# Start-of-kernel credits for the output-bank and output-store semaphores in a raw-Bass cross-attention kernel

A Trainium2 kernel in raw Bass, reviewed for correctness before it was run.

## The reference

~~~python
import numpy as np
import jax
import jax.numpy as jnp
def _softmax(x, axis=-1):
    return jax.nn.softmax(x, axis=axis)
def _gelu(x):
    return jax.nn.gelu(x, approximate=True)
def _silu(x):
    return jax.nn.silu(x)
def _sigmoid(x):
    return jax.nn.sigmoid(x)
def _layernorm(x, axis=-1, eps=1e-05):
    m = jnp.mean(x, axis=axis, keepdims=True)
    v = jnp.var(x, axis=axis, keepdims=True)
    return (x - m) / jnp.sqrt(v + eps)
def _scatter_add(tgt, idx, src, axis=0):
    return tgt.at[idx].add(src)
def _segment_sum(src, seg, n):
    return jax.ops.segment_sum(src, seg, n)
kernel_name = 'mk_xattn_seq_d1_seqx_r4_bcb896'
def setup_inputs(seed: int=0):
    np.random.seed(seed)
    _w = jnp.asarray
    def _rec_inputs():
        import jax
        import jax.numpy as jnp
        _rk = jax.random.key(seed)
        x = -0.0009896 + 1 * jax.random.normal(jax.random.fold_in(_rk, 1), (8, 256, 256), jnp.float32)
        _lenS = 256 - jax.random.randint(jax.random.fold_in(_rk, 7), (8,), 0, max(1, 256 // 4) + 1, jnp.int32)
        _lenS2 = 256 - jax.random.randint(jax.random.fold_in(_rk, 8), (8,), 0, max(1, 256 // 4) + 1, jnp.int32)
        _ctx_768P = jax.random.normal(jax.random.fold_in(_rk, 11), (8, 16, 192), jnp.float32)
        _ctx_768c = jax.random.dirichlet(jax.random.fold_in(_rk, 511), 0.3 * jnp.ones((16,), jnp.float32), (8, 256))
        _ctx_768t = jnp.einsum('bsk,bkd->bsd', _ctx_768c, _ctx_768P)
        _ctx_768t = _ctx_768t * jax.lax.rsqrt(jnp.mean(jnp.square(_ctx_768t)) + 1e-12) * 0.953939
        ctx_768 = 0.00095986 + 0.999812 * (_ctx_768t + 0.3 * jax.random.normal(jax.random.fold_in(_rk, 611), (8, 256, 192), jnp.float32))
        _validS = jnp.arange(256)[None, :] < _lenS[:, None]
        _validS2 = jnp.arange(256)[None, :] < _lenS2[:, None]
        _causal = jnp.tril(jnp.ones((256, 256), dtype=bool))
        mask_BxS2_if1 = jnp.where(jnp.ones((8, 256), dtype=bool), 1, 0).astype(jnp.int32)
        return (x, ctx_768, mask_BxS2_if1)
    x, ctx_768, mask_BxS2_if1 = _rec_inputs()
    def _L0_xattn_setup():
        import jax, jax.numpy as jnp
        import numpy as np
        import math
        H = 8
        D = 256
        D_I = 256
        D_L = 192
        EPS = 1e-05
        key = jax.random.key(seed)
        ks = jax.random.split(key, 8)
        B, NQ, NK = (8, 196, 128)
        img_embed = jax.random.normal(ks[0], (B, NQ, D_I), dtype=jnp.float32)
        sent_embed = jax.random.normal(ks[1], (B, NK, D_L), dtype=jnp.float32)
        atten_mask = jnp.ones((B, NK), dtype=jnp.int32)
        Wq = jax.random.normal(ks[2], (D_I, H * D), dtype=jnp.float32) * (1.0 / math.sqrt(D_I))
        Wk = jax.random.normal(ks[3], (D_L, H * D), dtype=jnp.float32) * (1.0 / math.sqrt(D_L))
        Wv = jax.random.normal(ks[4], (D_L, H * D), dtype=jnp.float32) * (1.0 / math.sqrt(D_L))
        Wo = jax.random.normal(ks[5], (H * D, D_I), dtype=jnp.float32) * (1.0 / math.sqrt(H * D))
        gamma = jnp.ones((D_I,), dtype=jnp.float32)
        beta = jnp.zeros((D_I,), dtype=jnp.float32)
        return {'img_embed': img_embed, 'sent_embed': sent_embed, 'atten_mask': atten_mask, 'Wq': Wq, 'Wk': Wk, 'Wv': Wv, 'Wo': Wo, 'gamma': gamma, 'beta': beta}
    _L0_xattn_all = _L0_xattn_setup()
    _L0_xattn_in = {k: v for k, v in _L0_xattn_all.items() if k in ('Wq', 'Wk', 'Wv', 'Wo', 'gamma', 'beta')}
    del _L0_xattn_all
    return {'x': x, 'ctx_768': ctx_768, 'mask_BxS2_if1': mask_BxS2_if1, 'L0_xattn_Wq': _L0_xattn_in['Wq'], 'L0_xattn_Wk': _L0_xattn_in['Wk'], 'L0_xattn_Wv': _L0_xattn_in['Wv'], 'L0_xattn_Wo': _L0_xattn_in['Wo'], 'L0_xattn_gamma': _L0_xattn_in['gamma'], 'L0_xattn_beta': _L0_xattn_in['beta']}
def reference(x, ctx_768, mask_BxS2_if1, L0_xattn_Wq, L0_xattn_Wk, L0_xattn_Wv, L0_xattn_Wo, L0_xattn_gamma, L0_xattn_beta):
    import jax
    import jax.numpy as jnp
    def _L0_xattn_ref(img_embed, sent_embed, atten_mask, Wq, Wk, Wv, Wo, gamma, beta):
        import jax, jax.numpy as jnp
        import numpy as np
        import math
        H = 8
        D = 256
        D_I = 256
        D_L = 192
        EPS = 1e-05
        B = img_embed.shape[0]
        Q = (img_embed @ Wq).reshape(B, -1, H, D).transpose(0, 2, 1, 3)
        K = (sent_embed @ Wk).reshape(B, -1, H, D).transpose(0, 2, 1, 3)
        V = (sent_embed @ Wv).reshape(B, -1, H, D).transpose(0, 2, 1, 3)
        score = jnp.einsum('bhqd,bhkd->bhqk', Q, K) / math.sqrt(D)
        mask = (atten_mask != 0)[:, None, None, :]
        score = jnp.where(mask, score, -jnp.inf)
        attn = jax.nn.softmax(score, axis=-1)
        ctx = jnp.einsum('bhqk,bhkd->bqhd', attn, V).reshape(B, -1, H * D)
        out = ctx @ Wo + img_embed
        mu = jnp.mean(out, axis=-1, keepdims=True)
        var = jnp.var(out, axis=-1, keepdims=True)
        return (out - mu) * jax.lax.rsqrt(var + EPS) * gamma + beta
    x = _L0_xattn_ref(x, ctx_768, mask_BxS2_if1, L0_xattn_Wq, L0_xattn_Wk, L0_xattn_Wv, L0_xattn_Wo, L0_xattn_gamma, L0_xattn_beta)
    return x
_drawn_inputs = setup_inputs
def setup_inputs(seed=0):
    import zlib
    import numpy as np
    out = dict(_drawn_inputs(seed))
    spreads = {'L0_xattn_gamma': (1.0, 0.2), 'L0_xattn_beta': (0.0, 0.1)}
    factors = {}
    for name, (base, spread) in spreads.items():
        noise = np.random.default_rng([zlib.crc32(name.encode()), seed]).standard_normal(out[name].shape)
        drawn = base * np.exp(spread * noise) if base else spread * noise
        out[name] = jnp.asarray(drawn.astype(out[name].dtype))
    for name, factor in factors.items():
        out[name] = (out[name] * factor).astype(out[name].dtype)
    return out
~~~

## The kernel before

This version passed the check below.

~~~python
from contextlib import ExitStack
import numpy as np
import concourse.bass as bass
from concourse import mybir
F32 = mybir.dt.float32
F32R = mybir.dt.float32r
I32 = mybir.dt.int32
ALU = mybir.AluOpType
ACT = mybir.ActivationFunctionType
P = 128
B = 8
S = 256
KV = 256
H = 8
D = 256
DI = 256
DL = 192
EPS = 1e-5
SCALE = 1.0 / D ** 0.5
UP = DL - P
PAIRS = H // 2
STEPS = B * PAIRS
QT = S // P
KT = KV // P
IT = DI // P
DT = D // P
PW = 2 * P + 2 * UP
MASKED = -3.0e38
def attention_kernel(nc, xT, x, ctxT, ctx, mask, wqT, wkT, wvT, wo, gamma, beta, out):
    es = ExitStack()
    with es:
        def sb(name, shape, dt=F32):
            return es.enter_context(nc.sbuf_tensor(name, shape, dt))
        def bank(name, shape):
            return es.enter_context(nc.psum_tensor(name, shape, F32))
        def sem(name):
            return es.enter_context(nc.semaphore(name))
        wq_raw = sb("wq_raw", [P, H * DT, DI])
        wk_raw = sb("wk_raw", [P, H * DT, DL])
        wv_raw = sb("wv_raw", [P, H * DT, DL])
        wo_raw = sb("wo_raw", [P, H * DT, DI])
        A_hi = sb("A_hi", [P, IT, PAIRS * PW], F32R)
        A_lo = sb("A_lo", [P, IT, PAIRS * PW], F32R)
        CL_hi = sb("CL_hi", [P, H, DI], F32R)
        CL_lo = sb("CL_lo", [P, H, DI], F32R)
        CU_hi = sb("CU_hi", [P, PAIRS, DI], F32R)
        CU_lo = sb("CU_lo", [P, PAIRS, DI], F32R)
        gamma_sb = sb("gamma_sb", [P, DI])
        beta_sb = sb("beta_sb", [P, DI])
        ident = sb("ident", [P, P])
        eps_col = sb("eps_col", [P, QT])
        power_col = sb("power_col", [P, QT])
        xT_raw = sb("xT_raw", [P, IT, S])
        xT_hi = sb("xT_hi", [P, IT, S], F32R)
        xT_lo = sb("xT_lo", [P, IT, S], F32R)
        ctxT_raw = sb("ctxT_raw", [P, 2, KV])
        ctxT_hi = sb("ctxT_hi", [P, 2, KV], F32R)
        ctxT_lo = sb("ctxT_lo", [P, 2, KV], F32R)
        ctx_raw = sb("ctx_raw", [P, KT, DL])
        ctxL_hi = sb("ctxL_hi", [P, KT, P], F32R)
        ctxL_lo = sb("ctxL_lo", [P, KT, P], F32R)
        ctxU_hi = sb("ctxU_hi", [P, KT, 3 * UP], F32R)
        ctxU_lo = sb("ctxU_lo", [P, KT, 3 * UP], F32R)
        mask_raw = sb("mask_raw", [P, KV], I32)
        mask_low = sb("mask_low", [P, KV])
        mask_bias = sb("mask_bias", [P, KV])
        x_res = sb("x_res", [P, QT, DI])
        gL_hi = sb("gL_hi", [P, 2, S], F32R)
        gL_lo = sb("gL_lo", [P, 2, S], F32R)
        gU = sb("gU", [P, 2, S], F32R)
        neg_scores = sb("neg_scores", [P, 2 * QT, KV])
        neg_max = sb("neg_max", [P, 2 * QT])
        probs = sb("probs", [P, 2 * QT, KV])
        row_sum = sb("row_sum", [P, 2 * QT])
        inv_sum = sb("inv_sum", [P, 2 * QT])
        pT_hi = sb("pT_hi", [P, KT, 2, S], F32R)
        pT_lo = sb("pT_lo", [P, KT, 2, S], F32R)
        tL_hi = sb("tL_hi", [P, 2, S], F32R)
        tL_lo = sb("tL_lo", [P, 2, S], F32R)
        tU_hi = sb("tU_hi", [P, S], F32R)
        tU_lo = sb("tU_lo", [P, S], F32R)
        y = sb("y", [P, QT, DI])
        y_scaled = sb("y_scaled", [P, QT, DI])
        y_out = sb("y_out", [P, QT, DI])
        stats = sb("stats", [P, QT, 6])
        mean_var = sb("mean_var", [P, QT, 2])
        var_eps = sb("var_eps", [P, QT])
        rstd = sb("rstd", [P, QT])
        score_bank = [bank("score_bank0", [P, QT, KV]), bank("score_bank1", [P, QT, KV])]
        pT_bank = [bank("pT_bank0", [P, KT, S]), bank("pT_bank1", [P, KT, S])]
        tL_bank = bank("tL_bank", [P, 2, S])
        tU_bank = bank("tU_bank", [P, 2, S])
        gL_bank = bank("gL_bank", [P, 2, S])
        out_bank = bank("out_bank", [P, QT, DI])
        gU_bank = score_bank[1]
        fold_banks = [pT_bank[0], pT_bank[1], tL_bank, tU_bank]
        q_weights_in = [sem(f"q_weights_in{j}") for j in range(PAIRS)]
        o_weights_in = [sem(f"o_weights_in{j}") for j in range(PAIRS)]
        affine_in = sem("affine_in")
        xT_in = sem("xT_in")
        ctxT_in = sem("ctxT_in")
        ctx_in = sem("ctx_in")
        mask_in = sem("mask_in")
        x_res_in = sem("x_res_in")
        out_stored = sem("out_stored")
        constants = sem("constants")
        pads_zeroed = sem("pads_zeroed")
        A_product = sem("A_product")
        A_hi_done = sem("A_hi_done")
        A_split = sem("A_split")
        C_product = sem("C_product")
        C_hi_done = sem("C_hi_done")
        C_split = sem("C_split")
        xT_hi_done = sem("xT_hi_done")
        xT_split = sem("xT_split")
        ctxT_hi_done = sem("ctxT_hi_done")
        ctxT_split = sem("ctxT_split")
        ctx_hi_done = sem("ctx_hi_done")
        ctx_split = sem("ctx_split")
        mask_lowered = sem("mask_lowered")
        mask_ready = sem("mask_ready")
        g_product = sem("g_product")
        g_hi_done = sem("g_hi_done")
        g_split = sem("g_split")
        scores_done = sem("scores_done")
        max_done = sem("max_done")
        exp_done = sem("exp_done")
        inv_done = sem("inv_done")
        probs_done = sem("probs_done")
        pT_done = sem("pT_done")
        pT_hi_done = sem("pT_hi_done")
        pT_split = sem("pT_split")
        t_product = sem("t_product")
        t_hi_done = sem("t_hi_done")
        t_split = sem("t_split")
        out_product = sem("out_product")
        y_done = sem("y_done")
        stats_done = sem("stats_done")
        mean_done = sem("mean_done")
        var_eps_done = sem("var_eps_done")
        rstd_done = sem("rstd_done")
        y_scaled_done = sem("y_scaled_done")
        y_out_done = sem("y_out_done")
        waits_passed = sem("waits_passed")
        block = es.enter_context(nc.Block())
        def batch_of(src, b):
            if isinstance(b, int):
                return src[b]
            return src[bass.ds(b, 1)].rearrange("o p a c -> p (o a) c")
        @block.sync
        def _(sp):
            def load_xT(b):
                sp.dma_start(xT_raw[:], batch_of(xT, b)).then_inc(xT_in, 16)
            def load_ctxT(b):
                sp.dma_start(ctxT_raw[:], batch_of(ctxT, b)).then_inc(ctxT_in, 16)
            def load_ctx(b):
                sp.dma_start(ctx_raw[:], batch_of(ctx, b)).then_inc(ctx_in, 16)
            def load_x_res(b):
                sp.dma_start(x_res[:], batch_of(x, b)).then_inc(x_res_in, 16)
            def load_mask(b):
                src = mask[b:b + 1] if isinstance(b, int) else mask[bass.ds(b, 1)]
                sp.dma_start(mask_raw[:], src.broadcast_to((P, KV))).then_inc(mask_in, 16)
            def store_out(b):
                sp.wait_ge(y_out_done, QT * b + QT)
                sp.dma_start(batch_of(out, b), y_out[:]).then_inc(out_stored, 16)
            per = 2 * DT
            for j in range(PAIRS):
                tiles = slice(j * per, (j + 1) * per)
                sp.dma_start(wk_raw[:, tiles], wkT[:, tiles]).then_inc(q_weights_in[j], 16)
                sp.dma_start(wq_raw[:, tiles], wqT[:, tiles]).then_inc(q_weights_in[j], 16)
                if j == 0:
                    load_xT(0)
            load_ctxT(0)
            load_mask(0)
            load_ctx(0)
            for j in range(PAIRS):
                tiles = slice(j * per, (j + 1) * per)
                sp.dma_start(wv_raw[:, tiles], wvT[:, tiles]).then_inc(o_weights_in[j], 16)
                sp.dma_start(wo_raw[:, tiles], wo[:, tiles]).then_inc(o_weights_in[j], 16)
            load_x_res(0)
            sp.dma_start(gamma_sb[:], gamma.broadcast_to((P, DI))).then_inc(affine_in, 16)
            sp.dma_start(beta_sb[:], beta.broadcast_to((P, DI))).then_inc(affine_in, 16)
            with sp.Fori(0, B - 1) as b:
                sp.wait_ge(xT_split, b + 1)
                load_xT(b + 1)
                sp.wait_ge(ctxT_split, b + 1)
                load_ctxT(b + 1)
                sp.wait_ge(mask_lowered, b + 1)
                load_mask(b + 1)
                sp.wait_ge(ctx_split, 2 * b + 2)
                load_ctx(b + 1)
                sp.wait_ge(y_done, b + 1)
                load_x_res(b + 1)
                store_out(b)
            store_out(B - 1)
            sp.wait_ge(out_stored, 16 * B)
        @block.tensor
        def _(pe):
            def split_products(into, pairs, first=True, last=True, shared=False):
                for n, (stationary, moving) in enumerate(pairs):
                    ins = nc.tensor.matmul(into, stationary, moving, start=first and n == 0,
                                           stop=last and n == len(pairs) - 1, skip_group_check=shared)
                return ins
            def fold_A(h):
                if h % 2 == 0:
                    pe.wait_ge(q_weights_in[h // 2], 32)
                if h >= len(fold_banks):
                    pe.wait_ge(A_split, 2 * (h - len(fold_banks)) + 2)
                dst = fold_banks[h % len(fold_banks)][:].rearrange("p a c -> p (a c)")
                for i in range(IT):
                    for d in range(DT):
                        ins = nc.tensor.matmul(dst[:, i * DL:(i + 1) * DL],
                                               wq_raw[:, h * DT + d, i * P:(i + 1) * P],
                                               wk_raw[:, h * DT + d, :], start=d == 0, stop=d == DT - 1)
                ins.then_inc(A_product, 1)
            def fold_C(j):
                pe.wait_ge(o_weights_in[j], 32)
                if j == 0:
                    pe.wait_ge(A_split, 2 * H)
                if j >= 2:
                    pe.wait_ge(C_split, 2 * (j - 2) + 2)
                lower, upper = fold_banks[2 * (j % 2)], fold_banks[2 * (j % 2) + 1]
                for hh in range(2):
                    h = 2 * j + hh
                    for d in range(DT):
                        ins = nc.tensor.matmul(lower[:, hh, :], wv_raw[:, h * DT + d, 0:P],
                                               wo_raw[:, h * DT + d, :], start=d == 0, stop=d == DT - 1)
                ins.then_inc(C_product, 1)
                for hh in range(2):
                    h = 2 * j + hh
                    for d in range(DT):
                        ins = nc.tensor.matmul(upper[hh * UP:(hh + 1) * UP, 0, :],
                                               wv_raw[:, h * DT + d, P:DL],
                                               wo_raw[:, h * DT + d, :], start=d == 0, stop=d == DT - 1)
                ins.then_inc(C_product, 1)
            def query_products(t, j, b):
                if j == 0:
                    pe.wait_ge(xT_split, b + 1)
                col = j * PW
                def tile(into, at):
                    pairs = []
                    for i in range(IT):
                        hi, lo = A_hi[:, i, at:at + P], A_lo[:, i, at:at + P]
                        pairs += [(hi, xT_hi[:, i, :]), (hi, xT_lo[:, i, :]), (lo, xT_hi[:, i, :])]
                    return split_products(into, pairs)
                tile(gL_bank[:, 0, :], col)
                tile(gL_bank[:, 1, :], col + P).then_inc(g_product, 1)
                if not (isinstance(t, int) and t == 0):
                    pe.wait_ge(max_done, 4 * t)
                tile(gU_bank[:, 0, :], col + 2 * P).then_inc(g_product, 1)
            def scores(t, j, b):
                if j == 0:
                    pe.wait_ge(ctxT_split, b + 1)
                for hh in range(2):
                    pe.wait_ge(g_split, 3 * t + 2 + hh)
                    for q in range(QT):
                        rows = slice(q * P, (q + 1) * P)
                        hi, lo, up = gL_hi[:, hh, rows], gL_lo[:, hh, rows], gU[:, hh, rows]
                        ins = split_products(score_bank[hh][:, q, :],
                                             [(hi, ctxT_hi[:, 0, :]), (hi, ctxT_lo[:, 0, :]), (lo, ctxT_hi[:, 0, :]),
                                              (up, ctxT_hi[:, 1, :]), (up, ctxT_lo[:, 1, :])])
                    ins.then_inc(scores_done, 1)
            def transposes(t):
                for hh in range(2):
                    pe.wait_ge(probs_done, 2 * t + 1 + hh)
                    for k in range(KT):
                        for q in range(QT):
                            ins = nc.tensor.transpose(pT_bank[hh][:, k, q * P:(q + 1) * P],
                                                      probs[:, hh * QT + q, k * P:(k + 1) * P], ident[:])
                    ins.then_inc(pT_done, 1)
            def context_products(t, j, b):
                if j == 0:
                    pe.wait_ge(ctx_split, 2 * b + 2)
                pe.wait_ge(pT_split, 2 * t + 2)
                pairs = []
                for k in range(KT):
                    hi, lo = ctxL_hi[:, k, :], ctxL_lo[:, k, :]
                    pairs += [(hi, pT_hi[:, k]), (hi, pT_lo[:, k]), (lo, pT_hi[:, k])]
                split_products(tL_bank[:], pairs).then_inc(t_product, 1)
                pairs = []
                for hh in range(2):
                    cols = slice(UP, 3 * UP) if hh == 0 else slice(0, 2 * UP)
                    for k in range(KT):
                        hi, lo = ctxU_hi[:, k, cols], ctxU_lo[:, k, cols]
                        pairs += [(hi, pT_hi[:, k, hh]), (hi, pT_lo[:, k, hh]), (lo, pT_hi[:, k, hh])]
                split_products(tU_bank[:, 0, :], pairs).then_inc(t_product, 1)
            def output_products(t, j, b):
                if j == 0 and not (isinstance(b, int) and b == 0):
                    pe.wait_ge(y_done, b)
                pe.wait_ge(t_split, 2 * t + 2)
                for q in range(QT):
                    rows = slice(q * P, (q + 1) * P)
                    pairs = []
                    for hh in range(2):
                        hi, lo, h = tL_hi[:, hh, rows], tL_lo[:, hh, rows], 2 * j + hh
                        pairs += [(hi, CL_hi[:, h]), (hi, CL_lo[:, h]), (lo, CL_hi[:, h])]
                    hi, lo = tU_hi[:, rows], tU_lo[:, rows]
                    pairs += [(hi, CU_hi[:, j]), (hi, CU_lo[:, j]), (lo, CU_hi[:, j])]
                    ins = split_products(out_bank[:, q, :], pairs, first=j == 0 and q == 0,
                                         last=j == PAIRS - 1, shared=True)
                ins.then_inc(out_product, 1)
            def step(t, j, b, before=True, after=True):
                jb, bb = (j - 1) % PAIRS, b - 1 if j == 0 else b
                ja, ba = (j + 1) % PAIRS, b + 1 if j == PAIRS - 1 else b
                if before:
                    transposes(t - 1)
                scores(t, j, b)
                if before:
                    context_products(t - 1, jb, bb)
                if after:
                    query_products(t + 1, ja, ba)
                if before:
                    output_products(t - 1, jb, bb)
            for h in range(H):
                fold_A(h)
            pe.wait_ge(A_split, 2 * H)
            query_products(0, 0, 0)
            step(0, 0, 0, before=False)
            for j in range(PAIRS):
                fold_C(j)
            pe.wait_ge(constants, 3)
            pe.wait_ge(C_split, 2 * PAIRS)
            with pe.Fori(0, B - 1) as b:
                for j in range(1, PAIRS):
                    step(PAIRS * b + j, j, b)
                step(PAIRS * b + PAIRS, 0, b + 1)
            for j in range(1, PAIRS):
                step(STEPS - PAIRS + j, j, B - 1, after=j < PAIRS - 1)
            transposes(STEPS - 1)
            context_products(STEPS - 1, PAIRS - 1, B - 1)
            output_products(STEPS - 1, PAIRS - 1, B - 1)
        @block.scalar
        def _(act):
            def hi_part(dst, src):
                return nc.scalar.activation(dst, src, ACT.Copy)
            def A_hi_part(h):
                act.wait_ge(A_product, h + 1)
                src = fold_banks[h % len(fold_banks)][:].rearrange("p a c -> p (a c)")[:, 0:IT * DL] \
                    .rearrange("p (i f) -> p i f", i=IT)
                low = (h // 2) * PW + (h % 2) * P
                up = (h // 2) * PW + 2 * P + (h % 2) * UP
                hi_part(A_hi[:, :, low:low + P], src[:, :, 0:P]).then_inc(A_hi_done, 1)
                hi_part(A_hi[:, :, up:up + UP], src[:, :, P:DL]).then_inc(A_hi_done, 1)
            def C_hi_part(j):
                lower, upper = fold_banks[2 * (j % 2)], fold_banks[2 * (j % 2) + 1]
                act.wait_ge(C_product, 2 * j + 1)
                hi_part(CL_hi[:, 2 * j:2 * j + 2, :], lower[:]).then_inc(C_hi_done, 1)
                act.wait_ge(C_product, 2 * j + 2)
                hi_part(CU_hi[:, j, :], upper[:, 0, :]).then_inc(C_hi_done, 1)
            def xT_hi_part(b):
                act.wait_ge(xT_in, 16 * b + 16)
                hi_part(xT_hi[:], xT_raw[:]).then_inc(xT_hi_done, 1)
            def ctxT_hi_part(b):
                act.wait_ge(ctxT_in, 16 * b + 16)
                hi_part(ctxT_hi[:], ctxT_raw[:]).then_inc(ctxT_hi_done, 1)
            def ctx_hi_part(b):
                act.wait_ge(ctx_in, 16 * b + 16)
                hi_part(ctxL_hi[:], ctx_raw[:, :, 0:P]).then_inc(ctx_hi_done, 1)
                hi_part(ctxU_hi[:, :, UP:2 * UP], ctx_raw[:, :, P:DL]).then_inc(ctx_hi_done, 1)
            def g_hi_part(t):
                act.wait_ge(g_product, 2 * t + 1)
                hi_part(gL_hi[:], gL_bank[:]).then_inc(g_hi_done, 1)
                act.wait_ge(g_product, 2 * t + 2)
                hi_part(gU[0:UP, 0, :], gU_bank[0:UP, 0, :]).then_inc(g_hi_done, 1)
                hi_part(gU[UP:P, 1, :], gU_bank[UP:P, 0, :]).then_inc(g_hi_done, 1)
            def exponentials(t):
                for n in range(2 * QT):
                    act.wait_ge(max_done, 4 * t + 1 + n)
                    nc.scalar.activation(probs[:, n, :], neg_scores[:, n, :], ACT.Exp,
                                         bias=neg_max[:, n:n + 1], scale=-1.0,
                                         accum_out=row_sum[:, n:n + 1]).then_inc(exp_done, 1)
            def pT_hi_part(t):
                for hh in range(2):
                    act.wait_ge(pT_done, 2 * t + 1 + hh)
                    hi_part(pT_hi[:, :, hh, :], pT_bank[hh][:]).then_inc(pT_hi_done, 1)
            def t_hi_part(t):
                act.wait_ge(t_product, 2 * t + 1)
                hi_part(tL_hi[:], tL_bank[:]).then_inc(t_hi_done, 1)
                act.wait_ge(t_product, 2 * t + 2)
                hi_part(tU_hi[:], tU_bank[:, 0, :]).then_inc(t_hi_done, 1)
            def step(t, j, b, before=True, after=True):
                if before:
                    pT_hi_part(t - 1)
                if j == PAIRS - 1 and after:
                    xT_hi_part(b + 1)
                exponentials(t)
                if before:
                    t_hi_part(t - 1)
                if j == PAIRS - 1 and after:
                    ctxT_hi_part(b + 1)
                if j == 0 and before:
                    ctx_hi_part(b)
                if after:
                    g_hi_part(t + 1)
            for h in range(H):
                A_hi_part(h)
            xT_hi_part(0)
            g_hi_part(0)
            ctxT_hi_part(0)
            step(0, 0, 0, before=False)
            ctx_hi_part(0)
            for j in range(PAIRS):
                C_hi_part(j)
            with act.Fori(0, B - 1) as b:
                for j in range(1, PAIRS):
                    step(PAIRS * b + j, j, b)
                step(PAIRS * b + PAIRS, 0, b + 1)
            for j in range(1, PAIRS):
                step(STEPS - PAIRS + j, j, B - 1, after=j < PAIRS - 1)
            pT_hi_part(STEPS - 1)
            t_hi_part(STEPS - 1)
        @block.vector
        def _(dve):
            def waited():
                dve.sem_inc(waits_passed, 1)
            def lo_part(dst, whole, hi):
                return nc.vector.tensor_tensor(dst, whole, hi.bitcast(F32), ALU.subtract)
            def A_lo_part(h):
                src = fold_banks[h % len(fold_banks)][:].rearrange("p a c -> p (a c)")[:, 0:IT * DL] \
                    .rearrange("p (i f) -> p i f", i=IT)
                low = (h // 2) * PW + (h % 2) * P
                up = (h // 2) * PW + 2 * P + (h % 2) * UP
                dve.wait_ge(A_hi_done, 2 * h + 2)
                lo_part(A_lo[:, :, low:low + P], src[:, :, 0:P], A_hi[:, :, low:low + P]).then_inc(A_split, 1)
                lo_part(A_lo[:, :, up:up + UP], src[:, :, P:DL], A_hi[:, :, up:up + UP]).then_inc(A_split, 1)
            def C_lo_part(j):
                lower, upper = fold_banks[2 * (j % 2)], fold_banks[2 * (j % 2) + 1]
                dve.wait_ge(C_hi_done, 2 * j + 1)
                lo_part(CL_lo[:, 2 * j:2 * j + 2, :], lower[:], CL_hi[:, 2 * j:2 * j + 2, :]).then_inc(C_split, 1)
                dve.wait_ge(C_hi_done, 2 * j + 2)
                lo_part(CU_lo[:, j, :], upper[:, 0, :], CU_hi[:, j, :]).then_inc(C_split, 1)
            def xT_lo_part(b):
                dve.wait_ge(xT_hi_done, b + 1)
                lo_part(xT_lo[:], xT_raw[:], xT_hi[:]).then_inc(xT_split, 1)
            def ctxT_lo_part(b):
                dve.wait_ge(ctxT_hi_done, b + 1)
                lo_part(ctxT_lo[:], ctxT_raw[:], ctxT_hi[:]).then_inc(ctxT_split, 1)
            def ctx_lo_part(b):
                dve.wait_ge(ctx_hi_done, 2 * b + 2)
                lo_part(ctxL_lo[:], ctx_raw[:, :, 0:P], ctxL_hi[:]).then_inc(ctx_split, 1)
                lo_part(ctxU_lo[:, :, UP:2 * UP], ctx_raw[:, :, P:DL],
                        ctxU_hi[:, :, UP:2 * UP]).then_inc(ctx_split, 1)
            def mask_part(b):
                dve.wait_ge(mask_in, 16 * b + 16)
                nc.vector.tensor_scalar(mask_low[:], mask_raw[:], 0, MASKED, ALU.is_equal,
                                        ALU.mult).then_inc(mask_lowered, 1)
                dve.wait_ge(mask_lowered, b + 1)
                nc.vector.tensor_scalar(mask_bias[:], mask_low[:], 4.0, None, ALU.mult).then_inc(mask_ready, 1)
            def g_lo_part(t):
                dve.wait_ge(g_hi_done, 3 * t + 1)
                lo_part(gL_lo[:], gL_bank[:], gL_hi[:]).then_inc(g_split, 1)
                dve.wait_ge(g_hi_done, 3 * t + 3)
                lo_part(gU[UP:P, 0, :], gU_bank[0:UP, 0, :], gU[0:UP, 0, :]).then_inc(g_split, 1)
                lo_part(gU[0:UP, 1, :], gU_bank[UP:P, 0, :], gU[UP:P, 1, :]).then_inc(g_split, 1)
            def maxima(t, b):
                for hh in range(2):
                    dve.wait_ge(mask_ready, b + 1)
                    dve.wait_ge(scores_done, 2 * t + 1 + hh)
                    waited()
                    for q in range(QT):
                        n = hh * QT + q
                        nc.vector.tensor_tensor_reduce(
                            out=neg_scores[:, n, :], in0=score_bank[hh][:, q, :], in1=mask_bias[:],
                            scale=-SCALE, scalar=3.0e38, op0=ALU.add, op1=ALU.min,
                            accum_out=neg_max[:, n:n + 1]).then_inc(max_done, 1)
            def inverse_sum(t, hh):
                dve.wait_ge(exp_done, 4 * t + QT * (hh + 1))
                nc.vector.reciprocal(inv_sum[:, QT * hh:QT * hh + QT],
                                     row_sum[:, QT * hh:QT * hh + QT]).then_inc(inv_done, 1)
            def pT_lo_part(t):
                for hh in range(2):
                    dve.wait_ge(pT_hi_done, 2 * t + 1 + hh)
                    lo_part(pT_lo[:, :, hh, :], pT_bank[hh][:], pT_hi[:, :, hh, :]).then_inc(pT_split, 1)
            def t_lo_part_lower(t):
                dve.wait_ge(t_hi_done, 2 * t + 1)
                lo_part(tL_lo[:], tL_bank[:], tL_hi[:]).then_inc(t_split, 1)
            def t_lo_part_upper(t):
                dve.wait_ge(t_hi_done, 2 * t + 2)
                lo_part(tU_lo[:], tU_bank[:, 0, :], tU_hi[:]).then_inc(t_split, 1)
            def residual_and_statistics(b):
                dve.wait_ge(x_res_in, 16 * b + 16)
                dve.wait_ge(out_product, PAIRS * b + PAIRS)
                nc.vector.tensor_tensor(y[:], out_bank[:], x_res[:], ALU.add).then_inc(y_done, 1)
                dve.wait_ge(y_done, b + 1)
                for q in range(QT):
                    nc.vector.bn_stats(stats[:, q, :], y[:, q, :]).then_inc(stats_done, 1)
                for q in range(QT):
                    dve.wait_ge(stats_done, QT * b + q + 1)
                    waited()
                    nc.vector.bn_aggr(mean_var[:, q, :], stats[:, q, :]).then_inc(mean_done, 1)
            def normalise(b):
                for q in range(QT):
                    if q == 0:
                        dve.wait_ge(mean_done, QT * b + QT)
                        dve.wait_ge(rstd_done, b + 1)
                    nc.vector.scalar_tensor_tensor(
                        y_scaled[:, q, :], y[:, q, :], mean_var[:, q, 0:1], gamma_sb[:],
                        ALU.subtract, ALU.mult).then_inc(y_scaled_done, 1)
                dve.wait_ge(out_stored, 16 * b)
                for q in range(QT):
                    dve.wait_ge(y_scaled_done, QT * b + q + 1)
                    nc.vector.scalar_tensor_tensor(
                        y_out[:, q, :], y_scaled[:, q, :], rstd[:, q:q + 1], beta_sb[:],
                        ALU.mult, ALU.add).then_inc(y_out_done, 1)
            def step(t, j, b, before=True, after=True, ends=None):
                if before:
                    pT_lo_part(t - 1)
                if j == PAIRS - 1 and after:
                    xT_lo_part(b + 1)
                maxima(t, b)
                inverse_sum(t, 0)
                if before:
                    t_lo_part_lower(t - 1)
                inverse_sum(t, 1)
                if before:
                    t_lo_part_upper(t - 1)
                if j == PAIRS - 1 and after:
                    ctxT_lo_part(b + 1)
                    mask_part(b + 1)
                if j == 0 and before:
                    ctx_lo_part(b)
                if after:
                    g_lo_part(t + 1)
                if ends is not None:
                    normalise(ends)
                if j == 0 and before:
                    residual_and_statistics(b - 1)
            for part in (ctxU_hi, ctxU_lo):
                nc.vector.memset(part[:].bitcast(F32), 0.0).then_inc(pads_zeroed, 1)
            for h in range(H):
                A_lo_part(h)
            xT_lo_part(0)
            g_lo_part(0)
            ctxT_lo_part(0)
            mask_part(0)
            step(0, 0, 0, before=False)
            ctx_lo_part(0)
            for j in range(PAIRS):
                C_lo_part(j)
            dve.wait_ge(affine_in, 32)
            step(1, 1, 0)
            with dve.Fori(0, B - 1) as b:
                step(PAIRS * b + 2, 2, b)
                step(PAIRS * b + 3, 3, b)
                step(PAIRS * b + 4, 0, b + 1)
                step(PAIRS * b + 5, 1, b + 1, ends=b)
            step(STEPS - 2, 2, B - 1)
            step(STEPS - 1, 3, B - 1, after=False)
            pT_lo_part(STEPS - 1)
            t_lo_part_lower(STEPS - 1)
            t_lo_part_upper(STEPS - 1)
            residual_and_statistics(B - 1)
            normalise(B - 1)
        @block.gpsimd
        def _(pool):
            nc.gpsimd.memset(ident[:], 0.0).then_inc(constants, 1)
            nc.gpsimd.memset(eps_col[:], EPS)
            nc.gpsimd.memset(power_col[:], -0.5).then_inc(constants, 1)
            pool.wait_ge(constants, 2)
            nc.gpsimd.affine_select(out=ident[:], in_=ident[:], compare_op=ALU.not_equal, fill=1.0, base=0,
                                    pattern=[[-1, P]], channel_multiplier=1).then_inc(constants, 1)
            def normalise_probs(t):
                for hh in range(2):
                    rows = slice(QT * hh, QT * hh + QT)
                    inv = inv_sum[:, rows].rearrange("p (n o) -> p n o", o=1).broadcast_to((P, QT, KV))
                    pool.wait_ge(inv_done, 2 * t + 1 + hh)
                    nc.gpsimd.tensor_tensor(probs[:, rows, :], probs[:, rows, :], inv, ALU.mult) \
                        .then_inc(probs_done, 1)
            def deviation(b):
                pool.wait_ge(mean_done, QT * b + QT)
                nc.gpsimd.tensor_tensor(var_eps[:], mean_var[:, :, 1], eps_col[:], ALU.add).then_inc(var_eps_done, 1)
                pool.wait_ge(var_eps_done, b + 1)
                nc.gpsimd.tensor_tensor(rstd[:], var_eps[:], power_col[:], ALU.pow).then_inc(rstd_done, 1)
            for j in range(PAIRS + 1):
                normalise_probs(j)
            with pool.Fori(1, B - 1) as b:
                deviation(b - 1)
                for j in range(1, PAIRS + 1):
                    normalise_probs(PAIRS * b + j)
            deviation(B - 2)
            for j in range(1, PAIRS):
                normalise_probs(STEPS - PAIRS + j)
            deviation(B - 1)
def kernel(x, ctx_768, mask_BxS2_if1, L0_xattn_Wq, L0_xattn_Wk, L0_xattn_Wv, L0_xattn_Wo, L0_xattn_gamma,
           L0_xattn_beta):
    import concourse.bacc as bacc
    from concourse.bass_utils import run_bass_kernel_spmd
    def tiles(a):
        *lead, rows, cols = a.shape
        return np.ascontiguousarray(np.moveaxis(a.reshape(*lead, rows // P, P, cols), -3, -2))
    x, ctx, mask = np.asarray(x), np.asarray(ctx_768), np.asarray(mask_BxS2_if1)
    wq, wk, wv, wo = (np.asarray(w) for w in (L0_xattn_Wq, L0_xattn_Wk, L0_xattn_Wv, L0_xattn_Wo))
    ctxT = ctx.transpose(0, 2, 1)
    arrays = {
        "xT": tiles(x.transpose(0, 2, 1)),
        "x": tiles(x),
        "ctxT": tiles(np.concatenate([ctxT, ctxT[:, P:]], axis=1)),
        "ctx": tiles(ctx),
        "mask": np.ascontiguousarray(mask),
        "wqT": tiles(wq.T),
        "wkT": tiles(wk.T),
        "wvT": tiles(wv.T),
        "wo": tiles(wo),
        "gamma": np.asarray(L0_xattn_gamma).reshape(1, DI),
        "beta": np.asarray(L0_xattn_beta).reshape(1, DI),
    }
    nc = bacc.Bacc("TRN2", target_bir_lowering=False, num_devices=1)
    inputs = {f"in_{name}": a for name, a in arrays.items()}
    args = [nc.dram_tensor(name, a.shape, mybir.dt.from_np(a.dtype), kind="ExternalInput").ap()
            for name, a in inputs.items()]
    out = nc.dram_tensor("out", (B, P, QT, DI), F32, kind="ExternalOutput").ap()
    attention_kernel(nc, *args, out)
    result = run_bass_kernel_spmd(nc, [inputs], core_ids=[0])
    rows = result.results[0]["out"]
    return np.ascontiguousarray(rows.transpose(0, 2, 1, 3)).reshape(B, S, DI)
~~~

## The change

The change makes two buffer-reuse handshakes uniform by giving each a credit at the start, so that the first batch waits for "buffer free" in the same form as every later batch. The residual-add semaphore becomes `out_bank_read`, with one credit from the vector engine. `out_stored` receives a credit of 16 from the sync engine. Every wait on the two semaphores moves up by one credit, and the special case for batch 0 in `output_products` goes away.

~~~diff
--- before.py
+++ after.py
@@ -133,9 +133,9 @@
         t_product = sem("t_product")
         t_hi_done = sem("t_hi_done")
         t_split = sem("t_split")
         out_product = sem("out_product")
-        y_done = sem("y_done")
+        out_bank_read = sem("out_bank_read")
         stats_done = sem("stats_done")
         mean_done = sem("mean_done")
         var_eps_done = sem("var_eps_done")
         rstd_done = sem("rstd_done")
@@ -162,8 +162,9 @@
                 sp.dma_start(mask_raw[:], src.broadcast_to((P, KV))).then_inc(mask_in, 16)
             def store_out(b):
                 sp.wait_ge(y_out_done, QT * b + QT)
                 sp.dma_start(batch_of(out, b), y_out[:]).then_inc(out_stored, 16)
+            sp.sem_inc(out_stored, 16)
             per = 2 * DT
             for j in range(PAIRS):
                 tiles = slice(j * per, (j + 1) * per)
                 sp.dma_start(wk_raw[:, tiles], wkT[:, tiles]).then_inc(q_weights_in[j], 16)
@@ -188,13 +189,13 @@
                 sp.wait_ge(mask_lowered, b + 1)
                 load_mask(b + 1)
                 sp.wait_ge(ctx_split, 2 * b + 2)
                 load_ctx(b + 1)
-                sp.wait_ge(y_done, b + 1)
+                sp.wait_ge(out_bank_read, b + 2)
                 load_x_res(b + 1)
                 store_out(b)
             store_out(B - 1)
-            sp.wait_ge(out_stored, 16 * B)
+            sp.wait_ge(out_stored, 16 * B + 16)
         @block.tensor
         def _(pe):
             def split_products(into, pairs, first=True, last=True, shared=False):
                 for n, (stationary, moving) in enumerate(pairs):
@@ -284,10 +285,10 @@
                         hi, lo = ctxU_hi[:, k, cols], ctxU_lo[:, k, cols]
                         pairs += [(hi, pT_hi[:, k, hh]), (hi, pT_lo[:, k, hh]), (lo, pT_hi[:, k, hh])]
                 split_products(tU_bank[:, 0, :], pairs).then_inc(t_product, 1)
             def output_products(t, j, b):
-                if j == 0 and not (isinstance(b, int) and b == 0):
-                    pe.wait_ge(y_done, b)
+                if j == 0:
+                    pe.wait_ge(out_bank_read, b + 1)
                 pe.wait_ge(t_split, 2 * t + 2)
                 for q in range(QT):
                     rows = slice(q * P, (q + 1) * P)
                     pairs = []
@@ -479,10 +480,10 @@
                 lo_part(tU_lo[:], tU_bank[:, 0, :], tU_hi[:]).then_inc(t_split, 1)
             def residual_and_statistics(b):
                 dve.wait_ge(x_res_in, 16 * b + 16)
                 dve.wait_ge(out_product, PAIRS * b + PAIRS)
-                nc.vector.tensor_tensor(y[:], out_bank[:], x_res[:], ALU.add).then_inc(y_done, 1)
-                dve.wait_ge(y_done, b + 1)
+                nc.vector.tensor_tensor(y[:], out_bank[:], x_res[:], ALU.add).then_inc(out_bank_read, 1)
+                dve.wait_ge(out_bank_read, b + 2)
                 for q in range(QT):
                     nc.vector.bn_stats(stats[:, q, :], y[:, q, :]).then_inc(stats_done, 1)
                 for q in range(QT):
                     dve.wait_ge(stats_done, QT * b + q + 1)
@@ -495,9 +496,9 @@
                         dve.wait_ge(rstd_done, b + 1)
                     nc.vector.scalar_tensor_tensor(
                         y_scaled[:, q, :], y[:, q, :], mean_var[:, q, 0:1], gamma_sb[:],
                         ALU.subtract, ALU.mult).then_inc(y_scaled_done, 1)
-                dve.wait_ge(out_stored, 16 * b)
+                dve.wait_ge(out_stored, 16 * b + 16)
                 for q in range(QT):
                     dve.wait_ge(y_scaled_done, QT * b + q + 1)
                     nc.vector.scalar_tensor_tensor(
                         y_out[:, q, :], y_scaled[:, q, :], rstd[:, q:q + 1], beta_sb[:],
@@ -524,8 +525,9 @@
                 if ends is not None:
                     normalise(ends)
                 if j == 0 and before:
                     residual_and_statistics(b - 1)
+            dve.sem_inc(out_bank_read, 1)
             for part in (ctxU_hi, ctxU_lo):
                 nc.vector.memset(part[:].bitcast(F32), 0.0).then_inc(pads_zeroed, 1)
             for h in range(H):
                 A_lo_part(h)
~~~

## The check

The check is the build for the chip, then a run in the instruction-level simulator with its race detector on. The run must end, and the outputs must be finite and agree with the reference within bounds. The ways it can end:

A. it passes
B. a data race: two accesses to the same memory (SBUF, PSUM or DRAM) that nothing orders, a PSUM bank conflict among them
C. a semaphore race: a wait that different increments can meet, or an increment or clear that is not ordered with a wait and can change what the wait sees
D. deadlock or hang: instructions wait on each other for ever, whether the build finds the cycle, the simulator stops, or the run times out
E. NaN or inf turns up in an output or on the way
F. wrong values: finite, but they differ from the reference by more than the check allows
G. a read of memory that was never written or still holds another tile's data, or an access out of bounds
H. the build refuses the kernel: no space, an operand or instruction that the hardware rules do not allow, or a check of the builder such as low-precision accumulation
I. the chip stops the program with an error

## The review, before the run

Only two semaphores change. Operands, layouts, tiles and arithmetic are untouched, and the earlier version passed, so the risk lies in counts, ordering and the new increment instructions.

**`out_bank_read`, counts.** The increments are `dve.sem_inc(out_bank_read, 1)` at the head of the vector stream and one per residual add. After the add of batch b the value is b+2, and it ends at 1+8 = 9.
- Tensor: `pe.wait_ge(out_bank_read, b + 1)` runs when `output_products` receives j == 0, which is inside `step(…, 1, b)`. At b=0 it needs 1, the credit. At b=7, after the loop, it needs 8, the credit plus adds 0 to 6. So the add of batch b-1 has read `out_bank` before the `start` matmul of batch b, as before.
- Vector: `dve.wait_ge(out_bank_read, b + 2)` follows the add of batch b. It needs 2 at b=0 and 9 at b=7. `bn_stats` therefore still waits for `y`.
- Sync: `sp.wait_ge(out_bank_read, b + 2)` precedes `load_x_res(b + 1)`, so `x_res` is overwritten only after add b.

**`out_bank_read`, ambiguity.** A wait could be met by the wrong increment only if a later add could run before that wait.
- Add b needs `out_product` at 4b+4, which lies behind the tensor wait of the same batch.
- Add b+1 needs `x_res_in` at 16(b+1)+16, which lies behind the sync wait of b.
- The credit and the adds are in one vector stream, with the credit first.

The Trainium skill's "PSUM — Partial Sum Buffer" warns that a sequencer-only increment does not signal completion of earlier engine work. Here the credit stands for no earlier work, since nothing has touched `out_bank` yet. Real completions are still attached to `tensor_tensor`.

**`out_stored`, counts.** `sp.sem_inc(out_stored, 16)` gives 16, and each of eight stores adds 16, for 144 in all.
- `dve.wait_ge(out_stored, 16 * b + 16)` needs 16 at b=0 and 128 at b=7, the credit plus stores 0 to 6. `y_out` is therefore not rewritten under a store.
- `sp.wait_ge(out_stored, 16 * B + 16)` needs 144, so the last store is covered.

**`out_stored`, ambiguity.** Store b waits for `y_out_done` at 2b+2. Both of those increments follow the vector wait at 16b+16, so partial DMA increments of store b cannot help meet it. Only one store is in flight at a time. The credit precedes all DMAs in the sync stream.

**Deadlock.** Both credits sit at the head of their streams with no wait before them. The vector engine's first wait on `out_stored` comes in the first loop trip, long after. The cycle of store, `y_out` and `out_stored` opens with the credit. `sp` waits for add b before `store_out(b)`, and add b does not depend on store b.

**Leftovers.** All five uses of `y_done` and its declaration are replaced. Register values such as `b + 1` and `b + 2` have the same form as waits already in the loops.

**Buffers and numerics.** `y`, `stats`, `mean_var`, `rstd` and `y_out` keep their order. `out_bank` still opens with `first=j == 0 and q == 0`. No new read of unwritten memory appears.

**Least trusted place.** `sp.sem_inc(out_stored, 16)` mixes an engine increment with DMA increments on one semaphore. The Trainium skill's "DMA: Bandwidth & Descriptors" advises a dedicated semaphore that is 0 at first DMA use. Here it is 16 when the first store starts. A strict builder or race detector could object to that, or to an engine increment of 16. `sem_inc` itself already builds, through `waited()`, but only with 1 and on a semaphore nobody waits for. By happens-before reasoning the credit is safe: it stays a multiple of 16, and the vector engine observes it before the first store can be issued.

Chances: A 76%, B 2%, C 10%, D 3%, E 0.5%, F 1%, G 0.5%, H 6%, I 1%.

Forecast: A.

## The result

The version passed the check.

## Which parts matter

Each of these was run through the same check:

- the change without its part at lines 499 to 528 (from `dve.wait_ge(out_stored, 16 * b)`) of the kernel before: deadlocked ("DeadlockException: Deadlock detected! / simulate(): machine quiescent with 13 timeline(s) still parked — deadlock: /   core 0 I-110: parked on SemWait { wait: SyncWait { sync_type: semaphore, id: 146, ant_name: Some("out_bank_read"), wait_mode: sem_ge_reg, wait_value: None, wait_reg: Some("SP_tmp_107") }, receive_overhead_ns: 0 }")

## Why

The change is a re-count. Each of two semaphores starts one credit higher, and each of their waits asks for one credit more. It needs every wait to have moved with its credit, and no wait that the wrong increment can meet.

**`out_bank_read` on the tensor engine.** The first use of `out_bank` is `output_products(0, 0, 0)`, reached from `step` at t=1, j=1 in the first loop trip. Before it stands `pe.wait_ge(out_bank_read, b + 1)`, which needs 1. Only `dve.sem_inc(out_bank_read, 1)` can supply that. The add of batch 0 waits for `out_product` at 4, and all four of those increments come after the tensor engine's wait. For batch b the wait needs the credit plus b adds, so add b-1 has read `out_bank` before the bank is opened again.

**What the run with a part left out shows.** Lines 499 to 528 hold two edits: the vector wait on `out_stored` and the credit on `out_bank_read`. Without them the run deadlocked, and the printed line is a wait on `out_bank_read` with the register `SP_tmp_107`.

By code order, the tensor engine parks at its wait for 1 before its first `out_product`. The vector engine finishes its part of t=1 and enters t=2. There `pT_lo_part(1)` needs `pT_hi_done`, which needs `transposes(1)`, and those stand behind the parked tensor wait.

The only remaining increments of `out_bank_read` are the adds, and the first of them, in `residual_and_statistics(0)`, is later still in the vector stream. So the tensor engine waits for the vector engine's add, and the vector engine waits for the tensor engine's transposes. The sync engine's `sp.wait_ge(out_bank_read, b + 2)` hangs on the same missing increments. The register name suggests that this is the wait printed; the other parked timelines are not printed.

**`out_bank_read` elsewhere.** `dve.wait_ge(out_bank_read, b + 2)` counts the credit and b+1 adds, so `bn_stats` reads `y` after the add of its own batch. Left at `b + 1`, it would be met by the credit and the earlier adds, and no semaphore would order `bn_stats` after the add of its own batch. The same slip on the sync engine would let `load_x_res(b + 1)` overwrite `x_res` before add b had read it. Neither was run.

**`out_stored`.** `sp.sem_inc(out_stored, 16)` stands before every DMA of its stream. `dve.wait_ge(out_stored, 16 * b + 16)` needs the credit plus b whole stores. Store b cannot help meet it, because `store_out` waits for both `y_out_done` increments of batch b, and those follow the vector wait. At most one store is in flight.

Left at `16 * b`, the wait for batch 1 would be met by the credit alone. The final wait at `16 * B + 16` is 144, the credit plus eight stores. Left at 128, it could end the sync stream before the last store landed. Neither was run.

**What is not settled.** The run with the part left out removed two edits together, and its deadlock is explained by the missing credit. It says nothing about the `out_stored` wait by itself. That the build and the race detector accept an engine increment of 16 on a semaphore that DMAs also raise is shown only by the pass.

## On a chip

The Trainium skill's "DMA: Bandwidth & Descriptors" says that a DMA gets a dedicated semaphore, which must be 0 at its first DMA use, and `out_stored` holds 16 when store 0 is issued. The simulator pass does not show whether that matters on a chip, and no chip run is shown. By the code the count stays a multiple of 16 between stores and only one store is in flight.

## The review in hindsight

The forecast of A was right. What decided it was the count at both ends of the batch loop: 1 at b=0 and 8 at b=7 for the tensor wait, 16 and 128 for the vector wait, 144 at the end. Beside it stood the test "A wait could be met by the wrong increment only if a later add could run before that wait", closed through `out_product` and `x_res_in`.

The deadlock paragraph noted that "Both credits sit at the head of their streams with no wait before them". The run with the part left out fits this: without the credit on `out_bank_read`, and without the raised `out_stored` wait, the kernel deadlocked, and by the code the missing credit accounts for it.

One small slip: "All five uses of `y_done` and its declaration" counts one too many. The kernel before has four uses (a wait each on the sync, tensor and vector engines, and one `then_inc`) plus the declaration. The conclusion that none is left over stands.

The place named as least trusted, `sp.sem_inc(out_stored, 16)`, could have failed as C or as H, which were given 10% and 6%. The pass showed that this check accepts it.

## What to carry to other kernels

When a handshake gets a starting credit, list every wait on that semaphore on every engine and raise each one by the credit, the final drain included; then put in numbers for the first and the last trip. Raising the first trip's wait above 0 makes the credit load-bearing: here batch 0's tensor wait went from `b`, which is 0, to `b + 1` (the removed special case was never taken, as no call passes a plain 0 for `b`), and the run without the credit and without the raised `out_stored` wait deadlocked. Check also that the credit stands ahead of any wait in its own stream, and that no later increment can meet a wait meant for an earlier one. Where DMAs raise the semaphore, only the full 16 of each transfer means that its data has landed, and a starting credit there departs from the rule, given under On a chip, that it must be 0 at its first DMA use; a simulator pass does not settle that.
